# A change to a kernel

A Trainium2 kernel in raw Bass. Each change is traced through the code before it is run; then its result is given, and at the end why.

## The inputs

From the reference program:

~~~python
kernel_name = 'mk_adj_preln_d1_adj_512_03c6d8'
_drawn_inputs = setup_inputs
def setup_inputs(seed: int = 0):
    np.random.seed(seed)
    _w = jnp.asarray
    def _rec_inputs():
        import jax
        import jax.numpy as jnp
        _gk = jax.random.key(seed)
        x = 7.34e-05 + 1 * jax.random.normal(jax.random.fold_in(_gk, 1), (16, 1024, 512), jnp.float32)
        _w = (1.0 + jnp.arange(1024, dtype=jnp.float32)) ** -0.5
        _w = _w / _w.mean()
        _pij = jnp.clip(0.015625 * _w[:, None] * _w[None, :], 0.0, 1.0)
        _a = jax.random.uniform(jax.random.fold_in(_gk, 2), (1024, 1024)) < _pij
        _a = jnp.logical_or(_a, jnp.swapaxes(_a, -1, -2))
        _a = jnp.logical_or(_a, jnp.eye(1024, dtype=bool))
        _af = _a.astype(jnp.float32)
        adj = _af
        return x, adj
    x, adj = _rec_inputs()
    def _L0_gnn_setup():
        import jax, jax.numpy as jnp
        import numpy as np
        B, N, D, H = (16, 1025, 512, 8)
        LN_EPS = 1e-05
        def _make_mask(key, n):
            n_proto = n - 1
            adj = jax.random.bernoulli(key, 0.03, (n_proto, n_proto)).astype(jnp.float32)
            adj = jnp.clip(adj + adj.T + jnp.eye(n_proto, dtype=jnp.float32), 0.0, 1.0)
            mask = jnp.zeros((n, n), dtype=jnp.float32)
            mask = mask.at[0, :].set(1.0).at[:, 0].set(1.0)
            mask = mask.at[1:, 1:].set(adj)
            return mask
        key = jax.random.key(seed)
        ks = jax.random.split(key, 7)
        s = 1.0 / np.sqrt(D)
        return {'x': jax.random.normal(ks[0], (B, N, D), dtype=jnp.float32), 'w_qkv': jax.random.uniform(ks[1], (D, 3 * D), dtype=jnp.float32, minval=-s, maxval=s), 'w_proj': jax.random.uniform(ks[2], (D, D), dtype=jnp.float32, minval=-s, maxval=s), 'b_proj': jnp.zeros((D,), dtype=jnp.float32), 'ln_gamma': jnp.ones((D,), dtype=jnp.float32), 'ln_beta': jnp.zeros((D,), dtype=jnp.float32), 'attn_mask': _make_mask(ks[3], N)}
    _L0_gnn_all = _L0_gnn_setup()
    _L0_gnn_in = {k: v for k, v in _L0_gnn_all.items() if k in ('w_qkv', 'w_proj', 'b_proj', 'ln_gamma', 'ln_beta', )}
    del _L0_gnn_all
    return {
        "x": x,
        "adj": adj,
        "L0_gnn_w_qkv": _L0_gnn_in["w_qkv"],
        "L0_gnn_w_proj": _L0_gnn_in["w_proj"],
        "L0_gnn_b_proj": _L0_gnn_in["b_proj"],
        "L0_gnn_ln_gamma": _L0_gnn_in["ln_gamma"],
        "L0_gnn_ln_beta": _L0_gnn_in["ln_beta"],
    }
def setup_inputs(seed=0):
    import zlib
    import numpy as np
    out = dict(_drawn_inputs(seed))
    spreads = {'L0_gnn_b_proj': (0.0, 0.1), 'L0_gnn_ln_gamma': (1.0, 0.2), 'L0_gnn_ln_beta': (0.0, 0.1)}
    factors = {}
    for name, (base, spread) in spreads.items():
        noise = np.random.default_rng([zlib.crc32(name.encode()), seed]).standard_normal(out[name].shape)
        drawn = base * np.exp(spread * noise) if base else spread * noise
        out[name] = jnp.asarray(drawn.astype(out[name].dtype))
    for name, factor in factors.items():
        out[name] = (out[name] * factor).astype(out[name].dtype)
    return out
~~~

## The kernel

This version passes the check below.

~~~python
from contextlib import ExitStack
import numpy as np
import concourse.bass as bass
from concourse import mybir
P = 128
B, N, D = 16, 1024, 512
HEADS = 8
HD = D // HEADS
TILES = N // P
KT = D // P
PAIRS = HEADS // 2
STEPS = 2 * TILES
CHUNKS = TILES // 2
SLOTS = PAIRS * STEPS
HALF = N // 2
XRING = 4
F32 = mybir.dt.float32
F32R = mybir.dt.float32r
F16 = mybir.dt.float16
BF16 = mybir.dt.bfloat16
I32 = mybir.dt.int32
ALU = mybir.AluOpType
ACT = mybir.ActivationFunctionType
AX_X = mybir.AxisListType.X
RMAX = bass.bass_isa.ReduceOp.max
EPS = 1e-5
ATT_SCALE = float(HD) ** -0.5
MASKED = -1e30
HUGE = 3e38
H_SCALE_LOG2 = 8
W_TOP_LOG2 = 13
MANT = 23
def fill_slots():
    fill = {}
    for t in range(TILES):
        fill[2 * t + 1] = ("proj", t)
    for i, s in enumerate((2, 4, 8, 12)):
        fill[s] = ("qk", 1, i)
    for i, s in enumerate((2, 4, 8, 12)):
        fill[STEPS + s] = ("qk", 2, i)
    for i, s in enumerate((1, 5, 9, 13)):
        fill[STEPS + s] = ("v", 1, i)
    for i, s in enumerate((2, 6, 10, 14)):
        fill[2 * STEPS + s] = ("qk", 3, i)
    for t in range(TILES):
        fill[3 * STEPS + t] = ("ht", t)
    for i in range(4):
        fill[3 * STEPS + TILES + 2 * i] = ("qk", 0, i)
        fill[3 * STEPS + TILES + 2 * i + 1] = ("v", 0, i)
    return fill
FILL = fill_slots()
LN_AT = 3 * STEPS
PREPARE = [FILL[s] for s in range(LN_AT, SLOTS)]
def build(nc, x, adj, w_qkv, w_proj, b_proj, gamma, beta, out):
    x_tiles = x.rearrange("b (t p) d -> (b t) p d", p=P)
    out_tiles = out.rearrange("b (t p) d -> (b t) p d", p=P)
    with ExitStack() as ctx:
        def sb(name, shape, dt):
            return ctx.enter_context(nc.sbuf_tensor(name, shape, dt))
        def psum(name, shape, dt):
            return ctx.enter_context(nc.psum_tensor(name, shape, dt))
        def sem(name):
            return ctx.enter_context(nc.semaphore(name))
        mask = sb("mask", [P, TILES, N], BF16)
        w_hi = sb("w_hi", [P, KT, 3 * D], F16)
        w_lo = sb("w_lo", [P, KT, 3 * D], F16)
        w_out = sb("w_out", [P, KT, D], F32)
        bias_b = sb("bias_b", [P, D], F32)
        gamma_b = sb("gamma_b", [P, D], F32)
        beta_b = sb("beta_b", [P, D], F32)
        ident = sb("ident", [P, P], F32)
        ht_hi = sb("ht_hi", [P, KT, N], F16)
        ht_lo = sb("ht_lo", [P, KT, N], F16)
        q_st = sb("q_st", [P, 2, 2, N], F32R)
        k_st = sb("k_st", [P, 2, 2, N], F32R)
        k_sw = sb("k_sw", [P, 2, 2, N], F32R)
        v = sb("v", [P, 2, TILES, 2 * P], F32)
        probs = sb("probs", [P, 2, N], F32)
        pt = sb("pt", [P, 2, 2, TILES, 2 * P], F32)
        ot = sb("ot", [P, PAIRS, N], F32)
        xt = sb("xt", [P, XRING, D], F32)
        o_t = sb("o_t", [P, 2, D], F32)
        norm_t = sb("norm_t", [P, D], F32)
        neg_max = sb("neg_max", [P, 2], F32)
        row_sum = sb("row_sum", [P, 2], F32)
        inv_sum = sb("inv_sum", [P, 2], F32)
        x_st = sb("x_st", [P, 2, 6], F32)
        x_mv = sb("x_mv", [P, 2, 2], F32)
        x_aff = sb("x_aff", [P, 2, 4], F32)
        o_st = sb("o_st", [P, 2, 6], F32)
        o_mv = sb("o_mv", [P, 2, 2], F32)
        o_aff = sb("o_aff", [P, 2, 2], F32)
        minus_half = sb("minus_half", [P, 1], F32)
        minus_one = sb("minus_one", [P, 1], F32)
        eps = sb("eps", [P, 1], F32)
        w_amax = sb("w_amax", [P, 8], F32)
        w_exp = sb("w_exp", [P, 4], I32)
        w_stage = pt[:].rearrange("p a h t n -> p (a h t n)")[:, 0:KT * 3 * D].rearrange(
            "p (k n) -> p k n", k=KT)
        adj_stage = pt[:].rearrange("p a h t n -> p (a h t n)").rearrange("p (t n) -> p t n", t=TILES)
        w_abs = v[:].rearrange("p a t n -> p (a t n)")[:, 0:3 * D].bitcast(I32)
        ps_s = psum("ps_s", [P, 2, N], F32)
        ps_t = psum("ps_t", [P, 2, 4, P], F32)
        ps_o = psum("ps_o", [P, 2, 2 * P], F32)
        ps_f = psum("ps_f", [P, HALF], F32)
        x_loaded = [sem(f"x_loaded{r}") for r in range(XRING)]
        out_stored = [sem(f"out_stored{r}") for r in range(XRING)]
        k_swapped = [sem(f"k_swapped{i}") for i in range(4)]
        w_loaded = sem("w_loaded")
        adj_loaded = sem("adj_loaded")
        w_out_loaded = sem("w_out_loaded")
        bias_loaded = sem("bias_loaded")
        gamma_loaded = sem("gamma_loaded")
        beta_loaded = sem("beta_loaded")
        zeroed = sem("zeroed")
        ident_ready = sem("ident_ready")
        consts_ready = sem("consts_ready")
        w_prep = sem("w_prep")
        w_max_ready = sem("w_max_ready")
        w_ready = sem("w_ready")
        mask_ready = sem("mask_ready")
        scores_ready = sem("scores_ready")
        masked = sem("masked")
        exp_ready = sem("exp_ready")
        inverted = sem("inverted")
        probs_ready = sem("probs_ready")
        transposed = sem("transposed")
        pt_ready = sem("pt_ready")
        heads_ready = sem("heads_ready")
        ot_ready = sem("ot_ready")
        done = {k: sem(f"{k}_done") for k in ("ht", "qk", "v", "proj")}
        high = {k: sem(f"{k}_high") for k in ("ht", "qk")}
        read = {k: sem(f"{k}_read") for k in ("ht", "qk", "v", "proj")}
        x_stats = sem("x_stats")
        x_moments = sem("x_moments")
        x_var = sem("x_var")
        x_neg = sem("x_neg")
        x_dev = sem("x_dev")
        x_affine = sem("x_affine")
        h_ready = sem("h_ready")
        o_stats = sem("o_stats")
        o_moments = sem("o_moments")
        o_var = sem("o_var")
        o_dev = sem("o_dev")
        o_normed = sem("o_normed")
        x_plus_beta = sem("x_plus_beta")
        x_plus_o = sem("x_plus_o")
        o_gamma = sem("o_gamma")
        out_ready = sem("out_ready")
        carried = sem("carried")
        block = ctx.enter_context(nc.Block())
        def count(unit, b):
            if unit[0] == "proj":
                return (b - 1) * TILES + unit[1] + 1
            if unit[0] == "ht":
                return (b + 1) * TILES + unit[1] + 1
            ahead = 1 if unit[1] == 0 else 0
            if unit[0] == "qk":
                return ((b + ahead) * PAIRS + unit[1]) * 4 + unit[2] + 1
            return ((b + ahead) * 2 + unit[1]) * 4 + unit[2] + 1
        def units_of(b, first, last):
            return {s: u for s, u in FILL.items()
                    if not (first and u[0] == "proj") and not (last and s >= LN_AT)}
        def since(eng, signal, n):
            if isinstance(n, int) and n <= 0:
                return
            eng.wait_ge(signal, n)
        def carry_wait():
            nc.vector.sem_inc(carried, 1)
        def ln_load(b, t):
            if isinstance(b, int) and b == 0:
                return t // XRING + 1
            return 4 * b - 2 + t // XRING + 1
        def res_load(b, t):
            if isinstance(b, int) and b == B - 1:
                return 4 * b + 2 + t // XRING + 1
            return 4 * b + 4 + t // XRING + 1
        def stores(b, t):
            return 2 * b + t // XRING + 1
        def run(engine_loop, batch):
            batch(0, True, False)
            with engine_loop(1, B - 1) as b:
                batch(b, False, False)
            batch(B - 1, False, True)
        @block.sync
        def _(sp):
            def load_ln(b, t):
                r = t % XRING
                if t >= XRING:
                    sp.wait_ge(done["ht"], count(("ht", t - XRING), b - 1))
                elif not (isinstance(b, int) and b <= 1):
                    sp.wait_ge(out_stored[r], 16 * stores(b - 2, t + XRING))
                elif b == 1:
                    sp.wait_ge(done["ht"], count(("ht", t + XRING), -1))
                sp.dma_start(xt[:, r, :], x_tiles[b * TILES + t]).then_inc(x_loaded[r], 16)
            def load_res(b, t):
                r = t % XRING
                if t >= XRING or (isinstance(b, int) and b == B - 1):
                    before = stores(b, t - XRING) if t >= XRING else stores(b - 1, t + XRING)
                    sp.wait_ge(out_stored[r], 16 * before)
                else:
                    sp.wait_ge(done["ht"], count(("ht", t + XRING), b))
                sp.dma_start(xt[:, r, :], x_tiles[b * TILES + t]).then_inc(x_loaded[r], 16)
            def store(b, t):
                r = t % XRING
                sp.wait_ge(out_ready, b * TILES + t + 1)
                sp.dma_start(out_tiles[b * TILES + t], xt[:, r, :]).then_inc(out_stored[r], 16)
            def swap(unit, b):
                _, pair, i = unit
                a = pair % 2
                sp.wait_ge(read["qk"], count(unit, b))
                for side in range(2):
                    to = slice(side * HD, side * HD + HD)
                    fro = slice((1 - side) * HD, (1 - side) * HD + HD)
                    keys = slice(i * HALF, (i + 1) * HALF)
                    sp.dma_start(k_sw[to, a, :, keys].bitcast(F32),
                                 k_st[fro, a, :, keys].bitcast(F32)).then_inc(k_swapped[2 * i + side], 16)
            def batch(b, first, last):
                units = units_of(b, first, last)
                for s in range(SLOTS):
                    unit = units.get(s - 1)
                    if unit and unit[0] == "qk" and unit[2] < 2:
                        swap(unit, b)
                    if not first:
                        if s % 2 and 5 <= s < 5 + 2 * TILES:
                            store(b - 1, (s - 5) // 2)
                        for t in range(TILES):
                            if s == max(0, 2 * t - 3):
                                load_res(b - 1, t)
                    if not last and 0 <= s - (LN_AT - 3) < TILES:
                        load_ln(b + 1, s - (LN_AT - 3))
            for t in range(XRING):
                sp.dma_start(xt[:, t, :], x_tiles[t]).then_inc(x_loaded[t], 16)
            for row, tile, signal in ((b_proj, bias_b, bias_loaded), (gamma, gamma_b, gamma_loaded),
                                      (beta, beta_b, beta_loaded)):
                sp.dma_start(tile[:], row.rearrange("(a n) -> a n", a=1).broadcast_to([P, D])).then_inc(signal, 16)
            sp.dma_start(w_stage, w_qkv.rearrange("(k p) n -> p k n", p=P)).then_inc(w_loaded, 16)
            sp.wait_ge(w_ready, 2)
            sp.dma_start(adj_stage, adj.rearrange("(t p) n -> p t n", p=P)).then_inc(adj_loaded, 16)
            for t in range(XRING, TILES):
                load_ln(0, t)
            sp.dma_start(w_out[:], w_proj.rearrange("(k p) n -> p k n", p=P)).then_inc(w_out_loaded, 16)
            for unit in PREPARE:
                if unit[0] == "qk" and unit[2] < 2:
                    swap(unit, -1)
            run(sp.Fori, batch)
            for t in range(TILES):
                load_res(B - 1, t)
                if t >= 1:
                    store(B - 1, t - 1)
            store(B - 1, TILES - 1)
            for r in range(XRING):
                sp.wait_ge(out_stored[r], 16 * stores(B - 1, XRING + r))
        @block.tensor
        def _(pe):
            def scores(b, w, s):
                g = b * SLOTS + w * STEPS + s
                a, h, j = w % 2, s % 2, 2 * (s // 4) + s % 4 // 2
                if s == 0:
                    pe.wait_ge(read["qk"], (b * PAIRS + w) * 4 + 3)
                    for i in range(4):
                        pe.wait_ge(k_swapped[i], 16 * (b * PAIRS + w + 1))
                if s == STEPS // 2:
                    pe.wait_ge(read["qk"], (b * PAIRS + w) * 4 + 4)
                since(pe, exp_ready, g - 1)
                for n in range(2):
                    keys = slice(n * HALF, (n + 1) * HALF)
                    q = q_st[:, a, h, j * P:(j + 1) * P]
                    nc.tensor.matmul(ps_s[:, s % 2, keys], q, k_sw[:, a, h, keys], start=True, stop=False)
                    last = nc.tensor.matmul(ps_s[:, s % 2, keys], q, k_st[:, a, h, keys], start=False, stop=True)
                last.then_inc(scores_ready, 1)
            def transposes(g, parity):
                pe.wait_ge(probs_ready, g + 1)
                for half in range(2):
                    since(pe, pt_ready, 2 * g - 1 + half)
                    for i in range(4):
                        t = half * 4 + i
                        last = nc.tensor.transpose(ps_t[:, half, i, :], probs[:, parity, t * P:(t + 1) * P], ident[:])
                    last.then_inc(transposed, 1)
            def values(b, w, c):
                n = (b * PAIRS + w) * CHUNKS + c
                pe.wait_ge(pt_ready, 8 * (n + 1))
                since(pe, ot_ready, n - 1)
                if c == 0 and w % 2 == 0:
                    pe.wait_ge(read["v"], (b * 2 + w // 2 + 1) * 4)
                for t in range(TILES):
                    for h in range(2):
                        col = (w % 2) * P + h * HD
                        last = nc.tensor.matmul(ps_o[h * HD:(h + 1) * HD, c % 2, :], v[:, w // 2, t, col:col + HD],
                                                pt[:, c % 2, h, t, :], start=(t == 0), stop=(t == TILES - 1))
                last.then_inc(heads_ready, 1)
            def split_matmuls(dst, stationary, moving):
                n = 0
                for k in range(KT):
                    for sa, mo in ((0, 1), (1, 0), (0, 0)):
                        last = nc.tensor.matmul(dst, stationary(k, sa), moving(k, mo),
                                                start=(n == 0), stop=(n == 3 * KT - 1))
                        n += 1
                return last
            def do(unit, b, before):
                if before:
                    pe.wait_ge(read[before[0][0]], count(*before))
                kind = unit[0]
                w_, h_ = (w_hi, w_lo), (ht_hi, ht_lo)
                if kind == "proj":
                    t = unit[1]
                    pe.wait_ge(ot_ready, ((b - 1) * PAIRS + PAIRS - 1) * CHUNKS + t // 2 + 1)
                    for k in range(KT):
                        last = nc.tensor.matmul(ps_f[:], ot[:, k, t * P:(t + 1) * P], w_out[:, k, :],
                                                start=(k == 0), stop=(k == KT - 1))
                elif kind == "ht":
                    t = unit[1]
                    pe.wait_ge(h_ready, count(unit, b))
                    for k in range(KT):
                        last = nc.tensor.transpose(ps_f[:, k * P:(k + 1) * P],
                                                   xt[:, t % XRING, k * P:(k + 1) * P], ident[:])
                elif kind == "qk":
                    _, pair, i = unit
                    col = (D if i < 2 else 0) + pair * P
                    rows = slice(i % 2 * HALF, (i % 2 + 1) * HALF)
                    last = split_matmuls(ps_f[:], lambda k, part: w_[part][:, k, col:col + P],
                                         lambda k, part: h_[part][:, k, rows])
                else:
                    _, half, i = unit
                    col = 2 * D + half * 2 * P
                    for e in range(2):
                        rows = slice((2 * i + e) * P, (2 * i + e + 1) * P)
                        last = split_matmuls(ps_f[:, e * 2 * P:(e + 1) * 2 * P],
                                             lambda k, part: h_[part][:, k, rows],
                                             lambda k, part: w_[part][:, k, col:col + 2 * P])
                last.then_inc(done[kind], 1)
            def batch(b, first, last):
                units = units_of(b, first, last)
                before = (PREPARE[-1], b - 1)
                for s in range(SLOTS):
                    g = b * SLOTS + s
                    scores(b, s // STEPS, s % STEPS)
                    if s >= 2 or not first:
                        transposes(g - 2, s % 2)
                    if s % 4 == 2 and (s > 2 or not first):
                        c = s // 4 - 1
                        if c >= 0:
                            values(b, c // CHUNKS, c % CHUNKS)
                        else:
                            values(b - 1, PAIRS - 1, CHUNKS - 1)
                    if s in units:
                        do(units[s], b, before)
                        before = (units[s], b)
            pe.wait_ge(ident_ready, 1)
            before = None
            for unit in PREPARE:
                if unit == ("qk", 0, 0):
                    pe.wait_ge(w_ready, 2)
                do(unit, -1, before)
                before = (unit, -1)
            pe.wait_ge(w_out_loaded, 16)
            run(pe.Fori, batch)
            for g in range(B * SLOTS - 2, B * SLOTS):
                transposes(g, g % 2)
            values(B - 1, PAIRS - 1, CHUNKS - 1)
            before = (("qk", PAIRS - 1, 3), B - 1)
            for t in range(TILES):
                do(("proj", t), B, before)
                before = (("proj", t), B)
        @block.vector
        def _(dve):
            def normalise(g, parity):
                dve.wait_ge(exp_ready, g + 1)
                nc.vector.reciprocal(inv_sum[:, parity:parity + 1], row_sum[:, parity:parity + 1]).then_inc(inverted, 1)
                dve.wait_ge(inverted, g + 1)
                nc.vector.tensor_scalar(probs[:, parity, :], probs[:, parity, :], inv_sum[:, parity:parity + 1],
                                        None, ALU.mult).then_inc(probs_ready, 1)
            def mask_and_max(g, s):
                dve.wait_ge(scores_ready, g + 1)
                carry_wait()
                j = 2 * (s // 4) + s % 4 // 2
                nc.vector.tensor_tensor_reduce(ps_s[:, s % 2, :], ps_s[:, s % 2, :], mask[:, j, :], -ATT_SCALE,
                                               HUGE, ALU.add, ALU.min, neg_max[:, s % 2:s % 2 + 1]).then_inc(masked, 1)
            def take(unit, b):
                kind, n = unit[0], count(unit, b)
                dve.wait_ge(done[kind], n)
                if kind == "proj":
                    t = unit[1]
                    dve.wait_ge(x_plus_o, n)
                    nc.vector.tensor_tensor(o_t[:, t % 2, :], ps_f[:], bias_b[:], ALU.add).then_inc(read[kind], 1)
                    dve.wait_ge(read[kind], n)
                    nc.vector.bn_stats(o_st[:, t % 2, :], o_t[:, t % 2, :]).then_inc(o_stats, 1)
                    dve.wait_ge(o_stats, n)
                    carry_wait()
                    nc.vector.bn_aggr(o_mv[:, t % 2, :], o_st[:, t % 2, :]).then_inc(o_moments, 1)
                elif kind == "ht":
                    rows = slice(unit[1] * P, (unit[1] + 1) * P)
                    dve.wait_ge(high[kind], n)
                    nc.vector.scalar_tensor_tensor(
                        out=ht_lo[:, :, rows], in0=ps_f[:].rearrange("p (k n) -> p k n", k=KT),
                        scalar=2.0 ** H_SCALE_LOG2, in1=ht_hi[:, :, rows], op0=ALU.mult,
                        op1=ALU.subtract).then_inc(read[kind], 1)
                elif kind == "qk":
                    _, pair, i = unit
                    dst = k_st if i < 2 else q_st
                    rows = slice(i % 2 * HALF, (i % 2 + 1) * HALF)
                    dve.wait_ge(high[kind], n)
                    for h in range(2):
                        here = slice(h * HD, (h + 1) * HD)
                        there = slice((1 - h) * HD, (1 - h) * HD + HD)
                        last = nc.vector.scalar_tensor_tensor(
                            out=dst[there, pair % 2, h, rows], in0=ps_f[here, :], scalar=w_exp[here, 2:3].bitcast(F32),
                            in1=dst[here, pair % 2, h, rows].bitcast(F32), op0=ALU.mult, op1=ALU.subtract)
                    last.then_inc(read[kind], 1)
                else:
                    _, half, i = unit
                    nc.vector.tensor_scalar(v[:, half, 2 * i:2 * i + 2, :], ps_f[:].rearrange("p (e n) -> p e n", e=2),
                                            w_exp[:, 2:3].bitcast(F32), None, ALU.mult).then_inc(read[kind], 1)
            def standardise(b, t):
                n = b * TILES + t + 1
                dve.wait_ge(o_dev, n)
                since(dve, out_ready, n - 1)
                nc.vector.tensor_scalar(norm_t[:], o_t[:, t % 2, :], o_mv[:, t % 2, 0:1], o_aff[:, t % 2, 1:2],
                                        ALU.subtract, ALU.mult).then_inc(o_normed, 1)
            def x_statistics(b, t):
                n = b * TILES + t + 1
                dve.wait_ge(x_loaded[t % XRING], 16 * ln_load(b, t))
                since(dve, x_affine, n - 2)
                nc.vector.bn_stats(x_st[:, t % 2, :], xt[:, t % XRING, :]).then_inc(x_stats, 1)
                dve.wait_ge(x_stats, n)
                carry_wait()
                nc.vector.bn_aggr(x_mv[:, t % 2, :], x_st[:, t % 2, :]).then_inc(x_moments, 1)
            def batch(b, first, last):
                units = units_of(b, first, last)
                for s in range(SLOTS):
                    g = b * SLOTS + s
                    if s >= 1 or not first:
                        normalise(g - 1, (s - 1) % 2)
                    if s == 0:
                        take(PREPARE[-1], b - 1)
                    elif s - 1 in units:
                        take(units[s - 1], b)
                    mask_and_max(g, s % STEPS)
                    if not first and s % 2 and 3 <= s < 3 + 2 * TILES:
                        standardise(b - 1, (s - 3) // 2)
                    if not last and 0 <= s - (LN_AT - 2) < TILES:
                        x_statistics(b + 1, s - (LN_AT - 2))
            def power_of_two(step):
                nc.vector.tensor_scalar(w_exp[:, 0:1], w_amax[:, 5:6].bitcast(I32), 0x7F800000, None,
                                        ALU.bitwise_and).then_inc(w_prep, 1)
                dve.wait_ge(w_prep, step + 1)
                nc.vector.tensor_scalar(w_exp[:, 3:4], w_exp[:, 0:1], float(40 << MANT), None,
                                        ALU.max).then_inc(w_prep, 1)
                dve.wait_ge(w_prep, step + 2)
                nc.vector.tensor_scalar(w_exp[:, 1:2], w_exp[:, 3:4], -1.0, float((254 + W_TOP_LOG2) << MANT),
                                        ALU.mult, ALU.add).then_inc(w_prep, 1)
                nc.vector.tensor_scalar(w_exp[:, 2:3], w_exp[:, 3:4], float(-((W_TOP_LOG2 + H_SCALE_LOG2) << MANT)),
                                        None, ALU.add).then_inc(w_prep, 1)
                dve.wait_ge(w_prep, step + 4)
            for t in range(2):
                x_statistics(0, t)
            dve.wait_ge(w_loaded, 16)
            for k in range(KT):
                if k:
                    dve.wait_ge(w_prep, 2 * k)
                nc.vector.tensor_scalar(w_abs, w_stage[:, k, :].bitcast(I32), 0x7FFFFFFF, None,
                                        ALU.bitwise_and).then_inc(w_prep, 1)
                dve.wait_ge(w_prep, 2 * k + 1)
                nc.vector.tensor_reduce(w_amax[:, k:k + 1], w_abs.bitcast(F32), AX_X, ALU.max).then_inc(w_prep, 1)
            dve.wait_ge(w_prep, 2 * KT)
            nc.vector.tensor_reduce(w_amax[:, 4:5], w_amax[:, 0:KT], AX_X, ALU.max).then_inc(w_prep, 1)
            dve.wait_ge(w_max_ready, 1)
            power_of_two(2 * KT + 1)
            nc.vector.tensor_scalar(w_hi[:], w_stage, w_exp[:, 1:2].bitcast(F32), None, ALU.mult).then_inc(w_ready, 1)
            dve.wait_ge(w_ready, 1)
            nc.vector.scalar_tensor_tensor(
                out=w_lo[:].rearrange("p k n -> p (k n)"), in0=w_stage.rearrange("p k n -> p (k n)"),
                scalar=w_exp[:, 1:2].bitcast(F32), in1=w_hi[:].rearrange("p k n -> p (k n)"),
                op0=ALU.mult, op1=ALU.subtract).then_inc(w_ready, 1)
            for t in range(2, TILES):
                x_statistics(0, t)
                take(("ht", t - 2), -1)
            take(("ht", TILES - 2), -1)
            take(("ht", TILES - 1), -1)
            dve.wait_ge(adj_loaded, 16)
            nc.vector.tensor_scalar(mask[:], adj_stage, 0.0, MASKED, ALU.is_equal, ALU.mult).then_inc(mask_ready, 1)
            for unit in PREPARE[TILES:-1]:
                take(unit, -1)
            dve.wait_ge(mask_ready, 1)
            dve.wait_ge(bias_loaded, 16)
            run(dve.Fori, batch)
            normalise(B * SLOTS - 1, 1)
            for t in range(TILES + 1):
                if t < TILES:
                    if t >= 2:
                        dve.wait_ge(o_normed, (B - 1) * TILES + t - 1)
                    take(("proj", t), B)
                if t:
                    standardise(B - 1, t - 1)
        @block.scalar
        def _(act):
            def high_part(unit, b):
                kind, n = unit[0], count(unit, b)
                act.wait_ge(done[kind], n)
                if kind == "ht":
                    rows = slice(unit[1] * P, (unit[1] + 1) * P)
                    nc.scalar.activation(ht_hi[:, :, rows], ps_f[:].rearrange("p (k n) -> p k n", k=KT),
                                         ACT.Copy, scale=2.0 ** H_SCALE_LOG2).then_inc(high[kind], 1)
                else:
                    _, pair, i = unit
                    dst = k_st if i < 2 else q_st
                    rows = slice(i % 2 * HALF, (i % 2 + 1) * HALF)
                    for h in range(2):
                        here = slice(h * HD, (h + 1) * HD)
                        last = nc.scalar.activation(dst[here, pair % 2, h, rows], ps_f[here, :], ACT.Copy,
                                                    scale=w_exp[here, 2:3].bitcast(F32))
                    last.then_inc(high[kind], 1)
            def copy_transposed(g, s, n):
                if s % 4 == 0:
                    since(act, heads_ready, n - 1)
                h, c, col = s % 2, s // 4 % 2, s % 4 // 2 * P
                for half in range(2):
                    act.wait_ge(transposed, 2 * g + half + 1)
                    nc.scalar.activation(pt[:, c, h, half * 4:half * 4 + 4, col:col + P], ps_t[:, half, :, :],
                                         ACT.Copy).then_inc(pt_ready, 1)
            def copy_heads(b, w, c):
                act.wait_ge(heads_ready, (b * PAIRS + w) * CHUNKS + c + 1)
                nc.scalar.activation(ot[:, w, c * 2 * P:(c + 1) * 2 * P], ps_o[:, c % 2, :],
                                     ACT.Copy).then_inc(ot_ready, 1)
            def exponential(g, parity):
                act.wait_ge(masked, g + 1)
                since(act, transposed, 2 * (g - 1))
                nc.scalar.activation(probs[:, parity, :], ps_s[:, parity, :], ACT.Exp,
                                     bias=neg_max[:, parity:parity + 1], scale=-1.0,
                                     accum_out=row_sum[:, parity:parity + 1]).then_inc(exp_ready, 1)
            def relu_norm(b, t):
                act.wait_ge(x_affine, b * TILES + t + 1)
                nc.scalar.activation(xt[:, t % XRING, :], xt[:, t % XRING, :], ACT.Relu,
                                     bias=x_aff[:, t % 2, 3:4], scale=x_aff[:, t % 2, 1:2]).then_inc(h_ready, 1)
            def batch(b, first, last):
                units = units_of(b, first, last)
                for s in range(SLOTS):
                    g = b * SLOTS + s
                    if s - 1 in units and units[s - 1][0] in ("ht", "qk"):
                        high_part(units[s - 1], b)
                    if s % 4 == 3 and (s > 3 or not first):
                        c = s // 4 - 1
                        if c >= 0:
                            copy_heads(b, c // CHUNKS, c % CHUNKS)
                        else:
                            copy_heads(b - 1, PAIRS - 1, CHUNKS - 1)
                    if s >= 2 or not first:
                        copy_transposed(g - 2, (s - 2) % STEPS, b * (SLOTS // 4) + (s - 2) // 4)
                    exponential(g, s % 2)
                    if not last and 0 <= s - (LN_AT - 1) < TILES:
                        relu_norm(b + 1, s - (LN_AT - 1))
            for t in range(TILES):
                relu_norm(0, t)
                high_part(("ht", t), -1)
            for unit in PREPARE:
                if unit[0] == "qk":
                    high_part(unit, -1)
            run(act.Fori, batch)
            for g in range(B * SLOTS - 2, B * SLOTS):
                copy_transposed(g, g % STEPS, g // 4)
            copy_heads(B - 1, PAIRS - 1, CHUNKS - 1)
        @block.gpsimd
        def _(pool):
            def x_scale_and_shift(b, t):
                n, a = b * TILES + t + 1, t % 2
                pool.wait_ge(x_moments, n)
                since(pool, h_ready, n - 2)
                nc.gpsimd.tensor_tensor(x_aff[:, a, 0:1], x_mv[:, a, 1:2], eps[:], ALU.add).then_inc(x_var, 1)
                nc.gpsimd.tensor_tensor(x_aff[:, a, 2:3], x_mv[:, a, 0:1], minus_one[:], ALU.mult).then_inc(x_neg, 1)
                pool.wait_ge(x_var, n)
                nc.gpsimd.tensor_tensor(x_aff[:, a, 1:2], x_aff[:, a, 0:1], minus_half[:], ALU.pow).then_inc(x_dev, 1)
                pool.wait_ge(x_neg, n)
                pool.wait_ge(x_dev, n)
                nc.gpsimd.tensor_tensor(x_aff[:, a, 3:4], x_aff[:, a, 2:3], x_aff[:, a, 1:2],
                                        ALU.mult).then_inc(x_affine, 1)
            def add_beta(b, t):
                n, r = b * TILES + t + 1, t % XRING
                pool.wait_ge(x_loaded[r], 16 * res_load(b, t))
                nc.gpsimd.tensor_tensor(xt[:, r, :], xt[:, r, :], beta_b[:], ALU.add).then_inc(x_plus_beta, 1)
            def finish(b, t):
                n, r, a = b * TILES + t + 1, t % XRING, t % 2
                pool.wait_ge(o_moments, n)
                nc.gpsimd.tensor_tensor(o_aff[:, a, 0:1], o_mv[:, a, 1:2], eps[:], ALU.add).then_inc(o_var, 1)
                pool.wait_ge(o_var, n)
                nc.gpsimd.tensor_tensor(o_aff[:, a, 1:2], o_aff[:, a, 0:1], minus_half[:], ALU.pow).then_inc(o_dev, 1)
                pool.wait_ge(x_plus_beta, n)
                nc.gpsimd.tensor_tensor(xt[:, r, :], xt[:, r, :], o_t[:, a, :], ALU.add).then_inc(x_plus_o, 1)
                pool.wait_ge(o_normed, n)
                nc.gpsimd.tensor_tensor(norm_t[:], norm_t[:], gamma_b[:], ALU.mult).then_inc(o_gamma, 1)
                pool.wait_ge(o_gamma, n)
                pool.wait_ge(x_plus_o, n + 2)
                nc.gpsimd.tensor_tensor(xt[:, r, :], xt[:, r, :], norm_t[:], ALU.add).then_inc(out_ready, 1)
            def batch(b, first, last):
                if not first:
                    add_beta(b - 1, 0)
                    for t in range(TILES):
                        if t + 1 < TILES:
                            add_beta(b - 1, t + 1)
                        finish(b - 1, t)
                if not last:
                    for t in range(TILES):
                        x_scale_and_shift(b + 1, t)
            nc.gpsimd.memset(ident[:], 0.0).then_inc(zeroed, 1)
            for tile, value in ((minus_half, -0.5), (minus_one, -1.0), (eps, EPS)):
                nc.gpsimd.memset(tile[:], value).then_inc(consts_ready, 1)
            for a in range(2):
                nc.gpsimd.memset(o_t[:, a, :], 0.0).then_inc(x_plus_o, 1)
            pool.wait_ge(zeroed, 1)
            nc.gpsimd.affine_select(out=ident[:], in_=ident[:], compare_op=ALU.not_equal, fill=1.0, base=0,
                                    pattern=[[-1, P]], channel_multiplier=1).then_inc(ident_ready, 1)
            pool.wait_ge(consts_ready, 3)
            x_scale_and_shift(0, 0)
            x_scale_and_shift(0, 1)
            pool.wait_ge(w_prep, 2 * KT + 1)
            nc.gpsimd.partition_all_reduce(w_amax[:, 5:6], w_amax[:, 4:5], P, RMAX).then_inc(w_max_ready, 1)
            for t in range(2, TILES):
                x_scale_and_shift(0, t)
            pool.wait_ge(beta_loaded, 16)
            pool.wait_ge(gamma_loaded, 16)
            run(pool.Fori, batch)
            add_beta(B - 1, 0)
            for t in range(TILES):
                if t + 1 < TILES:
                    add_beta(B - 1, t + 1)
                finish(B - 1, t)
INPUTS = ("x", "adj", "L0_gnn_w_qkv", "L0_gnn_w_proj", "L0_gnn_b_proj", "L0_gnn_ln_gamma", "L0_gnn_ln_beta")
def kernel(**inputs):
    import concourse.bacc as bacc
    from concourse.bass_utils import run_bass_kernel_spmd
    nc = bacc.Bacc("TRN2", target_bir_lowering=False, num_devices=1)
    arrays, args = {}, []
    for name in INPUTS:
        a = np.ascontiguousarray(inputs[name])
        arrays[f"in_{name}"] = a
        args.append(nc.dram_tensor(f"in_{name}", a.shape, mybir.dt.from_np(a.dtype), kind="ExternalInput").ap())
    args.append(nc.dram_tensor("out", (B, N, D), F32, kind="ExternalOutput").ap())
    build(nc, *args)
    r = run_bass_kernel_spmd(nc, [arrays], core_ids=[0])
    return r.results[0]["out"]
~~~

## The check

Each version is built for the chip and then run in the instruction-level simulator with its race detector on. The run must end, and the outputs must be finite and agree with the reference within bounds. A version can fail by a data race, a semaphore race, a deadlock, NaN or inf, wrong values, a read of memory that it has not written, or a refusal by the build. The simulator fills memory that was never written with NaN and refuses most reads of bytes that still belong to an earlier tile.

## Change 1, to the kernel above

~~~diff
--- before.py
+++ after.py
@@ -30,27 +30,24 @@
 H_SCALE_LOG2 = 8
 W_TOP_LOG2 = 13
 MANT = 23
-def fill_slots():
-    fill = {}
-    for t in range(TILES):
-        fill[2 * t + 1] = ("proj", t)
-    for i, s in enumerate((2, 4, 8, 12)):
-        fill[s] = ("qk", 1, i)
-    for i, s in enumerate((2, 4, 8, 12)):
-        fill[STEPS + s] = ("qk", 2, i)
-    for i, s in enumerate((1, 5, 9, 13)):
-        fill[STEPS + s] = ("v", 1, i)
-    for i, s in enumerate((2, 6, 10, 14)):
-        fill[2 * STEPS + s] = ("qk", 3, i)
-    for t in range(TILES):
-        fill[3 * STEPS + t] = ("ht", t)
-    for i in range(4):
-        fill[3 * STEPS + TILES + 2 * i] = ("qk", 0, i)
-        fill[3 * STEPS + TILES + 2 * i + 1] = ("v", 0, i)
-    return fill
-FILL = fill_slots()
-LN_AT = 3 * STEPS
-PREPARE = [FILL[s] for s in range(LN_AT, SLOTS)]
+PROJ_AT = (1, 3, 6, 9, 11, 14, 17, 19)
+HT_AT = (43, 44, 45, 46, 48, 49, 51, 52)
+QK_AT = ((53, 55, 59, 62), (4, 8, 12, 21), (23, 25, 27, 33), (37, 39, 41, 42))
+V_AT = ((47, 50, 57, 61), (29, 31, 35, 36))
+FILL = {}
+for t in range(TILES):
+    FILL[PROJ_AT[t]] = ("proj", t)
+    FILL[HT_AT[t]] = ("ht", t)
+for n, slots in enumerate(QK_AT):
+    for i, s in enumerate(slots):
+        FILL[s] = ("qk", n, i)
+for n, slots in enumerate(V_AT):
+    for i, s in enumerate(slots):
+        FILL[s] = ("v", n, i)
+assert len(FILL) == 2 * TILES + 4 * (len(QK_AT) + len(V_AT))
+def for_next(unit):
+    return unit[0] == "ht" or unit[0] in ("qk", "v") and unit[1] == 0
+PREPARE = [FILL[s] for s in sorted(FILL) if for_next(FILL[s])]
 def build(nc, x, adj, w_qkv, w_proj, b_proj, gamma, beta, out):
     x_tiles = x.rearrange("b (t p) d -> (b t) p d", p=P)
     out_tiles = out.rearrange("b (t p) d -> (b t) p d", p=P)
@@ -101,7 +98,7 @@
         w_abs = v[:].rearrange("p a t n -> p (a t n)")[:, 0:3 * D].bitcast(I32)
         ps_s = psum("ps_s", [P, 2, N], F32)
         ps_t = psum("ps_t", [P, 2, 4, P], F32)
-        ps_o = psum("ps_o", [P, 2, 2 * P], F32)
+        ps_o = psum("ps_o", [P, 2 * P], F32)
         ps_f = psum("ps_f", [P, HALF], F32)
         x_loaded = [sem(f"x_loaded{r}") for r in range(XRING)]
         out_stored = [sem(f"out_stored{r}") for r in range(XRING)]
@@ -160,7 +157,7 @@
             return ((b + ahead) * 2 + unit[1]) * 4 + unit[2] + 1
         def units_of(b, first, last):
             return {s: u for s, u in FILL.items()
-                    if not (first and u[0] == "proj") and not (last and s >= LN_AT)}
+                    if not (first and u[0] == "proj") and not (last and for_next(u))}
         def since(eng, signal, n):
             if isinstance(n, int) and n <= 0:
                 return
@@ -221,14 +218,14 @@
                     unit = units.get(s - 1)
                     if unit and unit[0] == "qk" and unit[2] < 2:
                         swap(unit, b)
-                    if not first:
-                        if s % 2 and 5 <= s < 5 + 2 * TILES:
-                            store(b - 1, (s - 5) // 2)
-                        for t in range(TILES):
-                            if s == max(0, 2 * t - 3):
-                                load_res(b - 1, t)
-                    if not last and 0 <= s - (LN_AT - 3) < TILES:
-                        load_ln(b + 1, s - (LN_AT - 3))
+                    for t in range(TILES):
+                        if not first and s == PROJ_AT[t] + 4:
+                            store(b - 1, t)
+                    for t in range(TILES):
+                        if not first and s == max(0, PROJ_AT[t] - 4):
+                            load_res(b - 1, t)
+                        if not last and s == HT_AT[t] - 4:
+                            load_ln(b + 1, t)
             for t in range(XRING):
                 sp.dma_start(xt[:, t, :], x_tiles[t]).then_inc(x_loaded[t], 16)
             for row, tile, signal in ((b_proj, bias_b, bias_loaded), (gamma, gamma_b, gamma_loaded),
@@ -277,18 +274,20 @@
                         t = half * 4 + i
                         last = nc.tensor.transpose(ps_t[:, half, i, :], probs[:, parity, t * P:(t + 1) * P], ident[:])
                     last.then_inc(transposed, 1)
-            def values(b, w, c):
+            def values(b, w, c, part):
                 n = (b * PAIRS + w) * CHUNKS + c
-                pe.wait_ge(pt_ready, 8 * (n + 1))
-                since(pe, ot_ready, n - 1)
-                if c == 0 and w % 2 == 0:
-                    pe.wait_ge(read["v"], (b * 2 + w // 2 + 1) * 4)
-                for t in range(TILES):
+                if part == 0:
+                    pe.wait_ge(pt_ready, 8 * (n + 1))
+                    since(pe, ot_ready, n)
+                    if c == 0 and w % 2 == 0:
+                        pe.wait_ge(read["v"], (b * 2 + w // 2 + 1) * 4)
+                for t in (2 * part, 2 * part + 1):
                     for h in range(2):
                         col = (w % 2) * P + h * HD
-                        last = nc.tensor.matmul(ps_o[h * HD:(h + 1) * HD, c % 2, :], v[:, w // 2, t, col:col + HD],
+                        last = nc.tensor.matmul(ps_o[h * HD:(h + 1) * HD, :], v[:, w // 2, t, col:col + HD],
                                                 pt[:, c % 2, h, t, :], start=(t == 0), stop=(t == TILES - 1))
-                last.then_inc(heads_ready, 1)
+                if part == 3:
+                    last.then_inc(heads_ready, 1)
             def split_matmuls(dst, stationary, moving):
                 n = 0
                 for k in range(KT):
@@ -337,19 +336,18 @@
                     scores(b, s // STEPS, s % STEPS)
                     if s >= 2 or not first:
                         transposes(g - 2, s % 2)
-                    if s % 4 == 2 and (s > 2 or not first):
-                        c = s // 4 - 1
-                        if c >= 0:
-                            values(b, c // CHUNKS, c % CHUNKS)
-                        else:
-                            values(b - 1, PAIRS - 1, CHUNKS - 1)
+                    c, part = divmod(s - 6, 4)
+                    if c >= 0:
+                        values(b, c // CHUNKS, c % CHUNKS, part)
+                    elif not first:
+                        values(b - 1, PAIRS - 1, CHUNKS + c, part)
                     if s in units:
                         do(units[s], b, before)
                         before = (units[s], b)
             pe.wait_ge(ident_ready, 1)
             before = None
             for unit in PREPARE:
-                if unit == ("qk", 0, 0):
+                if unit == next(u for u in PREPARE if u[0] != "ht"):
                     pe.wait_ge(w_ready, 2)
                 do(unit, -1, before)
                 before = (unit, -1)
@@ -357,7 +355,10 @@
             run(pe.Fori, batch)
             for g in range(B * SLOTS - 2, B * SLOTS):
                 transposes(g, g % 2)
-            values(B - 1, PAIRS - 1, CHUNKS - 1)
+            for part in (2, 3):
+                values(B - 1, PAIRS - 1, CHUNKS - 2, part)
+            for part in range(4):
+                values(B - 1, PAIRS - 1, CHUNKS - 1, part)
             before = (("qk", PAIRS - 1, 3), B - 1)
             for t in range(TILES):
                 do(("proj", t), B, before)
@@ -429,17 +430,16 @@
                 units = units_of(b, first, last)
                 for s in range(SLOTS):
                     g = b * SLOTS + s
+                    if s - 1 in units:
+                        take(units[s - 1], b)
+                    mask_and_max(g, s % STEPS)
                     if s >= 1 or not first:
                         normalise(g - 1, (s - 1) % 2)
-                    if s == 0:
-                        take(PREPARE[-1], b - 1)
-                    elif s - 1 in units:
-                        take(units[s - 1], b)
-                    mask_and_max(g, s % STEPS)
-                    if not first and s % 2 and 3 <= s < 3 + 2 * TILES:
-                        standardise(b - 1, (s - 3) // 2)
-                    if not last and 0 <= s - (LN_AT - 2) < TILES:
-                        x_statistics(b + 1, s - (LN_AT - 2))
+                    for t in range(TILES):
+                        if not first and s == PROJ_AT[t] + 2:
+                            standardise(b - 1, t)
+                        if not last and s == HT_AT[t] - 2:
+                            x_statistics(b + 1, t)
             def power_of_two(step):
                 nc.vector.tensor_scalar(w_exp[:, 0:1], w_amax[:, 5:6].bitcast(I32), 0x7F800000, None,
                                         ALU.bitwise_and).then_inc(w_prep, 1)
@@ -472,15 +472,12 @@
                 out=w_lo[:].rearrange("p k n -> p (k n)"), in0=w_stage.rearrange("p k n -> p (k n)"),
                 scalar=w_exp[:, 1:2].bitcast(F32), in1=w_hi[:].rearrange("p k n -> p (k n)"),
                 op0=ALU.mult, op1=ALU.subtract).then_inc(w_ready, 1)
-            for t in range(2, TILES):
-                x_statistics(0, t)
-                take(("ht", t - 2), -1)
-            take(("ht", TILES - 2), -1)
-            take(("ht", TILES - 1), -1)
+            for unit in PREPARE:
+                if unit[0] == "ht" and unit[1] + 2 < TILES:
+                    x_statistics(0, unit[1] + 2)
+                take(unit, -1)
             dve.wait_ge(adj_loaded, 16)
             nc.vector.tensor_scalar(mask[:], adj_stage, 0.0, MASKED, ALU.is_equal, ALU.mult).then_inc(mask_ready, 1)
-            for unit in PREPARE[TILES:-1]:
-                take(unit, -1)
             dve.wait_ge(mask_ready, 1)
             dve.wait_ge(bias_loaded, 16)
             run(dve.Fori, batch)
@@ -520,7 +517,7 @@
                                          ACT.Copy).then_inc(pt_ready, 1)
             def copy_heads(b, w, c):
                 act.wait_ge(heads_ready, (b * PAIRS + w) * CHUNKS + c + 1)
-                nc.scalar.activation(ot[:, w, c * 2 * P:(c + 1) * 2 * P], ps_o[:, c % 2, :],
+                nc.scalar.activation(ot[:, w, c * 2 * P:(c + 1) * 2 * P], ps_o[:],
                                      ACT.Copy).then_inc(ot_ready, 1)
             def exponential(g, parity):
                 act.wait_ge(masked, g + 1)
@@ -538,27 +535,29 @@
                     g = b * SLOTS + s
                     if s - 1 in units and units[s - 1][0] in ("ht", "qk"):
                         high_part(units[s - 1], b)
-                    if s % 4 == 3 and (s > 3 or not first):
-                        c = s // 4 - 1
+                    if s % 4 == 2:
+                        c = (s - 10) // 4
                         if c >= 0:
                             copy_heads(b, c // CHUNKS, c % CHUNKS)
-                        else:
-                            copy_heads(b - 1, PAIRS - 1, CHUNKS - 1)
+                        elif not first:
+                            copy_heads(b - 1, PAIRS - 1, CHUNKS + c)
                     if s >= 2 or not first:
                         copy_transposed(g - 2, (s - 2) % STEPS, b * (SLOTS // 4) + (s - 2) // 4)
                     exponential(g, s % 2)
-                    if not last and 0 <= s - (LN_AT - 1) < TILES:
-                        relu_norm(b + 1, s - (LN_AT - 1))
-            for t in range(TILES):
-                relu_norm(0, t)
-                high_part(("ht", t), -1)
+                    for t in range(TILES):
+                        if not last and s == HT_AT[t] - 1:
+                            relu_norm(b + 1, t)
+            relu_norm(0, 0)
             for unit in PREPARE:
-                if unit[0] == "qk":
+                if unit[0] == "ht" and unit[1] + 1 < TILES:
+                    relu_norm(0, unit[1] + 1)
+                if unit[0] != "v":
                     high_part(unit, -1)
             run(act.Fori, batch)
             for g in range(B * SLOTS - 2, B * SLOTS):
                 copy_transposed(g, g % STEPS, g // 4)
-            copy_heads(B - 1, PAIRS - 1, CHUNKS - 1)
+            for c in (CHUNKS - 2, CHUNKS - 1):
+                copy_heads(B - 1, PAIRS - 1, c)
         @block.gpsimd
         def _(pool):
             def x_scale_and_shift(b, t):
~~~

### Trace

1. The diff, in order.
 - `fill_slots` gives way to `PROJ_AT`, `HT_AT`, `QK_AT`, `V_AT`, `for_next` and a sorted `PREPARE`.
 - `ps_o` shrinks from [P,2,256] to [P,256] F32.
 - `units_of` filters by `for_next`.
 - Sync moves `store`, `load_res`, `load_ln`.
 - `values` is cut into four parts. The first `w_ready` wait and the tail change.
 - Vector runs take, mask, normalise. Its statistics slots and preparation order change.
 - Scalar moves `copy_heads`, `relu_norm` and its preparation and tail.

2. Table. Proj 1,3,6,9,11,14,17,19; ht 43-46,48,49,51,52; qk0 53,55,59,62; qk1 4,8,12,21; qk2 23,25,27,33; qk3 37,39,41,42; v0 47,50,57,61; v1 29,31,35,36. That is 40 distinct slots, which the assert wants. `LN_AT` has no printed use left. `PREPARE` is ht0-3, v0, ht4, ht5, v1, ht6, ht7, qk0, qk1, v2, qk2, v3, qk3. Counts per kind rise by one: v goes 8b+5..8 for half 1, then 8b+9..12 for the next half 0; qk goes pairs 1,2,3, then next 0.

3. Are the ht tiles ready for the early v units? v(0,0) reads tiles 0,1 and follows ht3; `before` waits for `read["ht"]` of ht3, itself after `high`. v(0,1) reads 2,3, v(0,2) reads 4,5, and v(0,3) reads 6,7, all transposed earlier. Current-batch readers of `ht_hi`/`ht_lo` end at slot 42, before ht0 at 43; `done["ht"]` comes after them in PE order, and the Trainium skill's TensorE page says matmuls complete in program order.

4. Are scores fed? w=1 starts at slot 16 and asks for `read["qk"]` three units: slots 4, 8, 12. The fourth, at 21, holds query rows 512 onward, and the wait for it stands at slot 24. w=2: 23,25,27 before 32, 33 before 40. w=3: 37,39,41 before 48, 42 before 56. Next w=0: 53,55,59 before 64, 62 before slot 8. Overwrites: pair 2 is written from 23, pair 0 was read through 15; pair 3 from 37 against reads through 31; next pair 0 from 53 against 47; pair 1 from 4 against 63. Swaps reuse a `k_swapped` semaphore only after its wait at 0,16,32,48.

5. v storage. Half 0 is rewritten from slot 47; its last values group (n=7) occupies 34..37. Half 1 is rewritten from 29; its last group ends at slot 5. First half-1 read at 38 waits 8b+8, produced by v(1,3) at slot 36 and taken at Vector slot 37. `w_abs` aliases v half 0, but its reductions have been waited by `w_prep` before any take.

6. `values` by hand. `divmod(s-6,4)`: s=6..9 give chunk 0 parts 0..3; s=63 gives chunk 14 part 1; the next batch has s=0,1 as c=-2 parts 2,3 and s=2..5 as c=-1. `CHUNKS + c` is 2 and 3. The tail runs parts 2,3 and then all four. The two heads write partitions 0-63 and 64-127, disjoint quadrants, each starting at t=0, so neither start clears the other.

7. Single `ps_o`: can the next group overwrite before the copy? Part 0 waits `ot_ready >= n`, covering copies 0..n-1. The copy of n-1 sits at Scalar slot 4n+6 and waits `heads_ready` from PE slot 4n+5; part 0 of n is PE slot 4n+6. Example: n=1, part 3 of 0 at PE 9, copy at Scalar 10, part 0 of 1 at PE 10. Scalar reached slot 10 needing from PE only work of slot 9 and earlier. No cycle. `(s-10)//4` gives -2 at s=2, -1 at 6, 0 at 10, 13 at 62; the tail copies 2 and 3.

8. pt reuse: chunk n begins being written at Scalar 4n+2 behind `heads_ready >= n-1`; group n-2 ends at PE 4n+1. Its four-slot reading therefore remains covered. ot reuse: copies into pair 0 chunks at 10,14,18,22 follow PE slots 9,13,17,21; old projections of those chunks ran at 1/3, 6/9, 11/14, 17/19. The slot 17 values group is chunk 2, while proj 6 reads chunk 3.

9. PSUM space: `ps_s` is 8192 bytes, `ps_t` 4096, `ps_o` 1024, `ps_f` 2048. Does `ps_f` begin at a bank boundary? Packed without padding it would begin at 13312 and its 512-column outputs would cross a bank. The allocator's placement for a raw tensor of half a bank is not printed, and the Trainium skill does not say. Padded to banks, the total is still eight. This stays open as a risk rather than a finding.

10. Vector order. `mask_and_max(g)` now precedes `normalise(g-1)`. It needs scores g, which of the exponentials need exp g-2 only. `normalise(g-1)` needs exp g-1, whose mask was in the previous slot. PE transposes g-2 need normalise g-2, Vector slot g-1. Exp g waits `transposed >= 2(g-1)`, protecting probs and row_sum; `neg_max` is protected by `scores_ready` behind exp g-2. No backward edge appears.

11. Adjacent units: PE slot 42 waits for qk(3,2) of 41. Scalar slot 42 begins with its high part, Vector slot 42 with its take; Scalar's exponential 41 depends on PE transposes in slot 41 before that unit. Then `copy_heads` at 42 feeds part 0 at PE 42. It closes.

12. Residual ring. Loads at 0,0,2,5,7,10,13,15; stores at 5,7,10,13,15,18,21,23. Load 4 at 7 follows store 0 at 5; loads 5,6,7 follow stores 1,2,3 at 7,10,13. Pool's finish(t) follows `add_beta(t+1)`: store 3 at 13 needs load 4 at 7, store 4 at 15 needs load 5 at 10, store 6 at 21 needs load 7 at 15. Standardise at 3,5,8,11,13,16,19,21 always lies before the next take at 4,7,10,12,15,18,20, so `out_ready >= n-1` in standardise(t-1) orders o_t reuse by take(t). The tail keeps its explicit `o_normed` wait.

13. Layer-norm ring. Loads at 39,40,41,42,44,45,47,48; statistics 41,42,43,44,46,47,49,50; relu 42,43,44,45,47,48,50,51. Load 4 waits ht0 at PE 43; loads 5,6,7 wait 44,45,46. First four wait stores issued by slot 23. Statistics n waits affine n-2, pool waits relu n-2: all earlier.

14. Preparation. Scalar does relu 0, relu 1, high ht0, relu 2, high ht1. Vector does statistics 2 before take ht0, 3 before ht1, 4 before ht2; load 4 needs ht0 transposed. Relu t+1 always has statistics t+1 already issued. PE waits `w_ready` at v(0,0), the first weight user, and Vector raised it before statistics 2. All takes now precede the mask, which depends only on `adj_loaded`. pt is first written by Scalar after masked, after the mask. No unit at slot 63 means the removed s==0 take loses nothing; `PREPARE[-1]` is taken at 63. For the last batch the final unit is qk(3,3), matching the tail's `before`.

15. Weighing: no race, cycle or stale read follows from the printed lines. The riskiest new access is part 0 writing the single `ps_o`, closed by `since(pe, ot_ready, n)`. The open risk is the bank placement of `ps_f`, which would surface as a refusal. The forecast is a pass.

Verdict before the run: it passes the check (chance of passing: 80 in 100).

### Result

The version passed the check.

## Why change 1 passed

A near version deadlocked:

~~~text
DeadlockException: Deadlock detected!
simulate(): machine quiescent with 17 timeline(s) still parked — deadlock:
  core 0 I-11365: parked on SemWait { wait: SyncWait { sync_type: semaphore, id: 145, ant_name: Some("x_moments"), wait_mode: sem_ge_imm, wait_value: Some(8), wait_reg: None }, receive_overhead_ns: 8 }
  core 0 I-491: parked on SemWait { wait: SyncWait { sync_type: semaphore, id: 142, ant_name: Some("v_read"), wait_mode: sem_ge_imm, wait_value: Some(1), wait_reg: None }, receive_overhead_ns: 12 }
[cut]
~~~

From that version to this one (the hunks that bear on the fault; 5 others are left out):

~~~diff
--- before.py
+++ after.py
@@ -473,14 +473,10 @@
                 scalar=w_exp[:, 1:2].bitcast(F32), in1=w_hi[:].rearrange("p k n -> p (k n)"),
                 op0=ALU.mult, op1=ALU.subtract).then_inc(w_ready, 1)
-            for t in range(2, TILES):
-                x_statistics(0, t)
-                take(("ht", t - 2), -1)
-            take(("ht", TILES - 2), -1)
-            take(("ht", TILES - 1), -1)
+            for unit in PREPARE:
+                if unit[0] == "ht" and unit[1] + 2 < TILES:
+                    x_statistics(0, unit[1] + 2)
+                take(unit, -1)
             dve.wait_ge(adj_loaded, 16)
             nc.vector.tensor_scalar(mask[:], adj_stage, 0.0, MASKED, ALU.is_equal, ALU.mult).then_inc(mask_ready, 1)
-            for unit in PREPARE:
-                if unit[0] != "ht":
-                    take(unit, -1)
             dve.wait_ge(mask_ready, 1)
             dve.wait_ge(bias_loaded, 16)
~~~

The easiest place to break was the preparation. `PREPARE` is now sorted by slot, so v(0,0) stands at slot 47 between ht3 at 46 and ht4 at 48. The tensor queue's `do` opens each unit with `pe.wait_ge(read[before[0][0]], count(*before))`. Before ht4 it therefore waits for `read["v"]` at 1, which only Vector's `take` of v(0,0) raises.

The near version's Vector took ht0 to ht7 first and the v units only after the mask. At t=6 its `take` of ht4 needs `high["ht"]` at 5, hence the ht4 transposes, hence the v take behind it in Vector's own queue. `x_statistics(0, 7)` is stuck there too. The message's parked waits match: `v_read` at 1 on the tensor side and `x_moments` at 8 on Pool, where n is t + 1.

Here `for unit in PREPARE:` with `take(unit, -1)` drains the units in the order in which the tensor queue produces them. `x_statistics(0, unit[1] + 2)` still precedes each ht take, for t up to 7. The rule comes from the code's waits. The single `ps_o` is a separate risk, closed by `since(pe, ot_ready, n)`.

On a chip. No chip run of this version is shown, and a pass in the simulator leaves that open.

The trace in hindsight. The forecast was right. Step 14 reached the deciding place: it checked the statistics-to-take order, and "All takes now precede the mask". It did not name the wait of ht4 for `read["v"]` at 1, so it closed the near version's cycle only in part. Step 7 closed the `ps_o` reuse fully: the copy of n-1 stands at Scalar slot 4n+6, and part 0 of n waits for it.

Step 9 rested on allocator placement that is not printed. The pass settles that the build accepts these PSUM tensors; it prints no addresses.

To carry over. When work units are reordered through one shared buffer, list the order in which the producer issues them beside the order in which each consumer drains them, in the preparation before the loop as well as inside it.
